# A change to a kernel

A Trainium2 kernel in raw Bass. Each change is traced through the code before it is run; then its result is given, and at the end why.

## The inputs

From the reference program:

~~~python
kernel_name = 'mk_metaformer_d1_conv_nhwc256_r2_303303'
~~~

The reference program's inputs, by name, type and shape:

~~~text
x: float32 [1, 64, 128, 128]
L0_conv_ln_w: float32 [64, 128, 128]
L0_conv_ln_b: float32 [64, 128, 128]
L0_conv_wq: float32 [128, 64]
L0_conv_wk: float32 [128, 64]
L0_conv_wv: float32 [128, 64]
L0_conv_wb: float32 [4, 64]
L0_conv_wg_w: float32 [128, 64]
L0_conv_wg_b: float32 [128]
L0_conv_wrep_w: float32 [64, 128]
L0_conv_wrep_b: float32 [64]
L0_ffn_Wg: float32 [128, 8]
L0_ffn_bg: float32 [8]
L0_ffn_W1: float32 [8, 128, 512]
L0_ffn_b1: float32 [8, 512]
L0_ffn_W2: float32 [8, 512, 128]
L0_ffn_b2: float32 [8, 128]
~~~

## The kernel

This version passes the check below. Parts that the changes do not touch are left out, as marked.

~~~python
from contextlib import ExitStack
import concourse.bass as bass
from concourse import mybir
P = 128
F32 = mybir.dt.float32
F32R = mybir.dt.float32r
F16 = mybir.dt.float16
I32 = mybir.dt.int32
ALU = mybir.AluOpType
ACT = mybir.ActivationFunctionType
AX_X = mybir.AxisListType.X
RSQRT_SEED = float(0x5F3759DF)
BIG = 3.0e38
class Chain:
    def __init__(self, engine, sem):
        self.engine, self.sem, self.count = engine, sem, 0
    def link(self, instruction):
        self.count += 1
        instruction.then_inc(self.sem, 1)
        self.engine.wait_ge(self.sem, self.count)
def wait(engine, sem, value):
    if isinstance(value, int) and value <= 0:
        return
    engine.wait_ge(sem, value)
def rsqrt(nc, chain, y, v, a, b):
    seed_bits = a.bitcast(I32)
    chain.link(nc.vector.tensor_scalar(seed_bits, v.bitcast(I32), 1, None, ALU.arith_shift_right))
    chain.link(nc.vector.tensor_scalar(y.bitcast(I32), seed_bits, -1.0, RSQRT_SEED, ALU.mult, ALU.add))
    for _ in range(3):
        chain.link(nc.vector.tensor_tensor(a, y, y, ALU.mult))
        chain.link(nc.vector.scalar_tensor_tensor(b, a, -0.5, v, ALU.mult, ALU.mult))
        chain.link(nc.vector.scalar_tensor_tensor(y, b, 1.5, y, ALU.add, ALU.mult))
def build(nc, x, ln_w, ln_b, wq, wk, wv, wb, wg_w, wg_b, wrep_w, wrep_b, Wg, bg, W1, b1, W2, b2, out):
    _, C, H, W = x.shape
    NH = wb.shape[0]
    HC = wq.shape[0]
    D = HC // NH
    HALF = H // 2
    R = 4
    UNITS = H // R
    NQ = R * W
    ROWSTATS = 6
    CH = 4
    CR = HALF // CH
    E, _, HID = W1.shape
    HB = HID // P
    TOKENS = C * H
    TILE = 256
    SLOT_TILES = TOKENS // TILE + E - 1
    TILES = 2 * SLOT_TILES
    ROW = W + 4
    IN_BUFS = 8
    YO_BUFS = 4
    B2_ROWS = 33
    WPIECE = E * HID // UNITS
    assert W == P and H == P and 2 * C == P and HC == P and UNITS % 2 == 0
    with ExitStack() as ctx:
        def sb(name, shape, dt=F32):
            return ctx.enter_context(nc.sbuf_tensor(name, shape, dt))
        def psum(name, shape=(P, 512), dt=F32):
            return ctx.enter_context(nc.psum_tensor(name, list(shape), dt))
        def sem(name):
            return ctx.enter_context(nc.semaphore(name))
# ... lines 64 to 88 left out
        bias_scale = sb("bias_scale", [P, 1])
# ... lines 90 to 102 left out
        before = sb("before", [P, P])
# ... lines 104 to 122 left out
        def sba(name, shape, dt=F32):
            return attention_memory.enter_context(nc.sbuf_tensor(name, shape, dt))
        x1 = sba("x1", [P, HALF, W])
        wraw = sba("wraw", [P, 4, 2, C])
        w4h = sba("w4h", [P, 4, P], F32R)
        w4l = sba("w4l", [P, 2, 4, P], F32R)
        wrep_raw = sba("wrep_raw", [C, HC])
        wrep_ordered = sba("wrep_ordered", [C, HC])
        wrepT = sba("wrepT", [P, P])
        wrep_h = sba("wrep_h", [P, P], F32R)
        wrep_l = sba("wrep_l", [P, P], F32R)
        bg_f = sba("bg_f", [P, HC])
        bg_h = sba("bg_h", [P, HC], F32R)
        bg_l = sba("bg_l", [P, HC], F32R)
        bias_rows = sba("bias_rows", [2 * NH, HALF * W])
        biasN = sba("biasN", [P, NH, P])
        xf = sba("xf", [P, NQ])
        xs = [sba(f"xs{p}", [P, NQ], F32R) for p in range(2)]
        qk = [[[sba(f"{n}{part}{p}", [P, NQ], F16) for p in range(2)] for part in "hl"] for n in "qk"]
        L = [sba(f"L{p}", [P, NH, R, P]) for p in range(2)]
        dve_square_junk = L[1][:].rearrange("p h i k -> p (h i k)")[:, 0:CR * W // 2]
        square_junk = L[0][:].rearrange("p h i k -> p (h i k)")[:, 0:CR * W // 2]
        lmin = [sba(f"lmin{p}", [P, NH * R]) for p in range(2)]
        ph = [sba(f"ph{p}", [P, NH * P], F16) for p in range(2)]
        pl = [sba(f"pl{p}", [P, NH * P], F16) for p in range(2)]
        vh = [sba(f"vh{p}", [P, R, NH, D + 1], F16) for p in range(2)]
        vl = [sba(f"vl{p}", [P, R, NH, D + 1], F16) for p in range(2)]
        gt = [sba(f"gt{p}", [P, R, HC]) for p in range(2)]
        turn = [sba(f"turn{k}", [P, 1]) for k in range(2)]
        rden = [sba(f"rden{k}", [P, 2, NH]) for k in range(2)]
        on = [sba(f"on{k}", [P, 2, HC]) for k in range(2)]
        og = [sba(f"og{p}", [P, R, HC]) for p in range(2)]
        w4 = og[0]
        ogT_h = sba("ogT_h", [P, NQ], F32R)
        ogT_l = sba("ogT_l", [P, NQ], F32R)
        attention_memory.close()
        def sbm(name, shape, dt=F32):
            return ctx.enter_context(nc.sbuf_tensor(name, shape, dt))
        pay = sbm("pay", [P, HALF, ROW])
        w_h = [sbm(f"w{n}_h", [P, E, HB, P], F16) for n in (1, 2)]
        w_l = [sbm(f"w{n}_l", [P, E, HB, P], F16) for n in (1, 2)]
        b2_parts = sbm("b2_parts", [B2_ROWS, E, HB, P], F32R)
        ones_x = sbm("ones_x", [B2_ROWS, P], F32R)
        rows_all = sbm("rows_all", [P, IN_BUFS, 2, ROW])
# ... lines 167 to 180 left out
        pos = [sbm(f"pos{k}", [P, HALF], I32) for k in range(2)]
        fx_h = [sbm(f"fx_h{p}", [P, TILE], F16) for p in range(2)]
        fx_l = [sbm(f"fx_l{p}", [P, TILE], F16) for p in range(2)]
        hh = [sbm(f"hh{p}", [P, HB, TILE], F16) for p in range(2)]
        hl = [sbm(f"hl{p}", [P, HB, TILE], F16) for p in range(2)]
        yo = [sbm(f"yo{b}", [P, 2, P]) for b in range(YO_BUFS)]
        pay_place = pay[:].bitcast(I32)[:, :, W + 1]
        row_place = [r.bitcast(I32) for r in rows_in]
        routed = [nc.dram_tensor(f"routed{k}", [SLOT_TILES * TILE, ROW], F32, kind="Internal").ap() for k in range(2)]
        expert_out = [nc.dram_tensor(f"expert_out{k}", [TOKENS + SLOT_TILES * TILE, W], F32, kind="Internal").ap() for k in range(2)]
        S = [psum(f"S{h}") for h in range(NH)]
        PT = [psum(f"PT{i}") for i in range(2)]
        A = psum("A")
        B = psum("B")
        AB = [A, B]
# ... lines 196 to 211 left out
        bias_copied = sem("bias_copied")
        bias_in = sem("bias_in")
        wrep_transposed = sem("wrep_transposed")
        wb_in = sem("wb_in")
        sums_ready = sem("sums_ready")
        wrep_reordered = sem("wrep_reordered")
        weights_ready = sem("weights_ready")
        xf_ready = sem("xf_ready")
        xs_high = sem("xs_high")
        xs_ready = sem("xs_ready")
        s_full = sem("s_full")
        qk_full = sem("qk_full")
        qk_high = sem("qk_high")
        qk_low = sem("qk_low")
        vg_full = sem("vg_full")
        vg_high = sem("vg_high")
        vg_low = sem("vg_low")
        norm_done = sem("norm_done")
        og_part = sem("og_part")
        ogt_low = sem("ogt_low")
        res_done = sem("res_done")
        logits_ready = sem("logits_ready")
        exp_done = sem("exp_done")
        pt_full = sem("pt_full")
        ph_ready = sem("ph_ready")
        pl_ready = sem("pl_ready")
        pv_done = sem("pv_done")
        rden_ready = sem("rden_ready")
        og_ready = sem("og_ready")
        ogt_full = sem("ogt_full")
        ogt_high = sem("ogt_high")
        oproj_done = sem("oproj_done")
        ffn_in = sem("ffn_in")
        small_in = sem("small_in")
        wsq_ready = sem("wsq_ready")
        b1_summing = sem("b1_summing")
        b1_summed = sem("b1_summed")
        dve_step2 = sem("dve_step2")
        wsq_summed = sem("wsq_summed")
        hscale_ready = sem("hscale_ready")
# ... lines 252 to 288 left out
        LEAD = 8
        def chunk(c):
            return slice(c * CR, (c + 1) * CR)
        block = ctx.enter_context(nc.Block())
        FIRST = 6
        LAST = UNITS + 3
        def attention_steps(step, engine):
            for s in range(FIRST):
                step(s, s % 2)
            with engine.Fori(FIRST // 2, UNITS // 2) as g:
                step(2 * g, 0)
                step(2 * g + 1, 1)
            for s in range(UNITS, LAST):
                step(s, s % 2)
        def unit(s, p, delay, operation, *args):
            u = s - delay
            if not isinstance(u, int) or 0 <= u < UNITS:
                operation(u, (p + delay) % 2, *args)
        def rows(u, p):
            if isinstance(u, int):
                return slice((u // 2) * R, (u // 2) * R + R)
            g0 = (u - p) * (R // 2)
            return bass.ds(g0, R)
        BODY = 8
        LOOPS = (5, 45, 77)
        def tile_steps(engine, step, extra=None):
            assert LOOPS[2] == TILES - 1 and all((b - a) % BODY == 0 for a, b in zip(LOOPS, LOOPS[1:]))
            e = None
# ... lines 317 to 328 left out
        def tile_stages(s):
            if not isinstance(s, int):
                return True, True, True, True
            return s + 1 < TILES, 0 <= s < TILES, 1 <= s <= TILES, s >= 2
        def tile_at(t):
            return slice(t, t + 1) if isinstance(t, int) else bass.ds(t, 1)
        def sent_count(b, t):
            return 32 * ((t - b) // YO_BUFS + 1) if t >= b else 0
        def expert_of(engine, table, t, step):
            return engine.value_load(table[0:1, tile_at(t)], min_val=0, max_val=(E - 1) * step)
        GROUPS = HALF // R
        def pool_rows(g):
            return 1 + g % 2
        def row_statistics(first, stop):
            for i in range(first, stop):
                last = nc.vector.bn_stats(rowstat[:, i, :], xt[:, i, :])
            return last
        def row_scales(chain, k, eps):
            me, ve = rowstat[:, k, 1], rowstat[:, k, 2]
            mo, vo = rowstat[:, k, 4], rowstat[:, k, 5]
            chain.link(nc.vector.tensor_tensor(mean[:, k], me, mo, ALU.add))
            chain.link(nc.vector.tensor_scalar(mean[:, k], mean[:, k], 0.5, None, ALU.mult))
            chain.link(nc.vector.tensor_tensor(tmp_a[:, k], me, mo, ALU.subtract))
            chain.link(nc.vector.scalar_tensor_tensor(tmp_a[:, k], tmp_a[:, k], 0.25, tmp_a[:, k], ALU.mult, ALU.mult))
            chain.link(nc.vector.tensor_tensor(tmp_b[:, k], ve, vo, ALU.add))
            chain.link(nc.vector.scalar_tensor_tensor(var[:, k], tmp_b[:, k], 1.0 / W, tmp_a[:, k], ALU.mult, ALU.add))
            chain.link(nc.vector.tensor_scalar(rstd2[:, k], var[:, k], eps, None, ALU.add))
            rsqrt(nc, chain, rstd[:, k], rstd2[:, k], tmp_a[:, k], tmp_b[:, k])
        def power_of_two(chain, scale, square, bits, bits2):
            chain.link(nc.vector.tensor_scalar(bits, square.bitcast(I32), 23, None, ALU.arith_shift_right))
            chain.link(nc.vector.tensor_scalar(bits2, bits, -125.0, None, ALU.add))
            chain.link(nc.vector.tensor_scalar(bits, bits2, 1, None, ALU.arith_shift_right))
            chain.link(nc.vector.tensor_scalar(bits2, bits, -1.0, 141.0, ALU.mult, ALU.add))
            chain.link(nc.vector.tensor_scalar(scale.bitcast(I32), bits2, 23, None, ALU.arith_shift_left))
        @block.sync
        def _(sp):
# ... lines 365 to 375 left out
            for n in range(2):
                sp.wait_ge(bias_copied, (n + 1) * HALF // R // 2)
                some = slice(n * HALF // 2, (n + 1) * HALF // 2)
                for f in range(2):
                    for h in range(NH):
                        sp.dma_start(biasN[f * C + some.start:f * C + some.stop, h, :],
                                     bias_rows[f * NH + h:f * NH + h + 1, :].rearrange(
                                         "o (i k) -> o i k", i=HALF)[:, some, :]).then_inc(bias_in, 16)
            sp.wait_ge(x1_ready, CH)
            sp.dma_start(w_raw[0][:].rearrange("p a r w -> p (a r w)").rearrange("p (e h) -> p e h", e=E),
# ... lines 386 to 388 left out
            for e in range(E):
                sp.dma_start(b1_sb[:, e, :], b1[e].rearrange("(b p) -> p b", p=P),
                             allow_slow_non_contiguous=True).then_inc(small_in, 16)
            sp.wait_ge(const_ready, 1)
            for row in (0, B2_ROWS - 1):
# ... lines 394 to 396 left out
            for k in range(2):
# ... lines 398 to 400 left out
                sp.dma_start(empty[:, :, W + 1:W + 2].bitcast(I32), dump_place[:].unsqueeze(2),
                             allow_slow_non_contiguous=True).then_inc(blanked, 16)
                sp.dma_start(empty[:, :, W + 2:ROW],
                             blank[:, W + 2:ROW].unsqueeze(1).broadcast_to([P, SLOT_TILES * TILE // P, 2])).then_inc(blanked, 16)
            routed_v = [r.rearrange("(t k p) w -> t p k w", k=2, p=P) for r in routed]
            outputs_v = [e[0:TOKENS].rearrange("(c f i) w -> f c i w", f=2, i=HALF) for e in expert_out]
            def sent_through(t):
                for b in range(YO_BUFS):
                    wait(sp, y_sent[b], sent_count(b, t))
            def load_rows(t):
                slot, n = divmod(t, SLOT_TILES)
                wait(sp, y_sent[t % YO_BUFS], sent_count(t % YO_BUFS, t - IN_BUFS))
                sp.dma_start(rows_in[t % IN_BUFS], routed_v[slot][n]).then_inc(rows_loaded[t % IN_BUFS], 16)
            LATER = SLOT_TILES + IN_BUFS
# ... lines 415 to 440 left out
        def _(pool):
# ... lines 442 to 446 left out
            for f in range(2):
                pool.dma_start(wb_sb[f * C:(f + 1) * C, f * NH:(f + 1) * NH], wb.rearrange("h c -> c h"),
                               allow_slow_non_contiguous=True).then_inc(wb_in, 16)
            chain.link(nc.gpsimd.memset(ones[:], 1.0))
            chain.link(nc.gpsimd.memset(bg_f[:], 0.0))
# ... lines 452 to 469 left out
            def copy_x1(u, p):
                if p == 0:
                    wait(pool, xs_ready, u)
                    nc.gpsimd.tensor_copy(xf[:].rearrange("p (r w) -> p r w", w=W), x1[:, rows(u, 0), :]).then_inc(xf_ready, 1)
            def low_x(u, p):
                hi = slice(p * C, (p + 1) * C)
                lo = slice((1 - p) * C, (2 - p) * C)
                pool.wait_ge(xs_high, u + 1)
                wait(pool, og_ready, 2 * (u - 2))
                nc.gpsimd.tensor_tensor(xs[p][lo], xf[hi], xs[p][hi], ALU.subtract).then_inc(xs_ready, 1)
            def gate(u, p, half):
                pool.wait_ge(norm_done, 2 * u + half + 1)
                if half == 0:
                    wait(pool, ogt_full, u - 1)
                    pool.wait_ge(xs_ready, min(u + 3, UNITS) if isinstance(u, int) else u + 3)
                k = slice(2 * half, 2 * half + 2)
                nc.gpsimd.tensor_tensor(og[p][:, k, :], gt[p][:, k, :], on[half][:], ALU.mult).then_inc(og_part, 1)
                pool.wait_ge(og_part, 2 * u + half + 1)
                nc.gpsimd.tensor_tensor(og[p][:, k, :], og[p][:, k, :], on[half][:], ALU.add).then_inc(og_ready, 1)
            def step(s, p):
                unit(s, p, 0, copy_x1)
                unit(s, p, 3, gate, 0)
                unit(s, p, 3, gate, 1)
                unit(s, p, 0, low_x)
# ... lines 494 to 503 left out
            def scatter_rows(k, i):
                pool.indirect_dma_start(routed[k], bass.IndirectOffsetOnAxis(ap=pos[k][:, i:i + 1], axis=0),
                                        pay[:, i, :], None).then_inc(scattered[k], 16)
            def send_rows(t):
                pool.wait_ge(y_ready, t + 1)
                if t + 2 < TILES:
                    pool.wait_ge(h_full, 2 * (t + 2) + 1)
                for k in range(2):
                    pool.indirect_dma_start(
                        expert_out[t // SLOT_TILES],
                        bass.IndirectOffsetOnAxis(ap=row_place[t % IN_BUFS][:, k, W + 1:W + 2], axis=0),
                        yo[t % YO_BUFS][:, k, :], None).then_inc(y_sent[t % YO_BUFS], 16)
            pool.wait_ge(meta_ready, 1)
            for i in range(HALF):
# ... lines 518 to 527 left out
        def _(act):
# ... lines 529 to 537 left out
            act.wait_ge(w_in, 12 * 16)
            nc.scalar.activation(wrep_ordered[:].rearrange("o (h c) -> o h c", h=NH),
                                 wrep_raw[:].rearrange("o (c h) -> o h c", h=NH), ACT.Copy).then_inc(wrep_reordered, 1)
            for n in range(3):
                chain.link(nc.scalar.activation(square_junk[:, 0:C], wraw[:, n, 0, :], ACT.Square,
# ... lines 543 to 547 left out
            for c in range(CH):
                act.wait_ge(x1_ready, c + 1)
                for k in range(2 if c < CH // 2 else 0):
                    last = nc.scalar.activation(square_junk.rearrange("p (r w) -> p r w", w=W),
                                                x1[:, c * CR + k * CR // 2:c * CR + (k + 1) * CR // 2, :],
                                                ACT.Square, accum_out=xsq[:, 2 * c + k:2 * c + k + 1])
                    if c == CH // 2 - 1 and k == 1:
                        last.then_inc(squares_ready, 1)
                    else:
                        chain.link(last)
                for n in range(c * (CR // R), (c + 1) * (CR // R)):
                    act.wait_ge(bias_done, n + 1)
                    nc.scalar.activation(bias_rows[:, n * NQ:(n + 1) * NQ], S[n % 4][0:2 * NH, :], ACT.Copy).then_inc(bias_copied, 1)
            def high_x(u, p):
                act.wait_ge(xf_ready, (u - p) // 2 + 1)
                wait(act, vg_full, 2 * (u - 1))
                hi = slice(p * C, (p + 1) * C)
                nc.scalar.activation(xs[p][hi], xf[hi], ACT.Copy).then_inc(xs_high, 1)
            def high_qk(u, p, n):
                act.wait_ge(qk_full, 2 * u + n + 1)
                if n == 0:
                    wait(act, s_full, 2 * (u - 1))
                nc.scalar.activation(qk[n][0][p][:], A[:], ACT.Copy).then_inc(qk_high, 1)
            def gate_and_high_v(u, p, half):
                act.wait_ge(vg_full, 2 * u + half + 1)
                wait(act, og_ready, 2 * (u - 2) + half + 1)
                av = A[:].rearrange("p (r s c) -> p r s c", r=2, s=2)
                nc.scalar.activation(gt[p][:, 2 * half:2 * half + 2, :], av[:, :, 1, :], ACT.Tanh, scale=0.5)
                nc.scalar.activation(vh[p][:, 2 * half:2 * half + 2, :, 0:D],
                                     av[:, :, 0, :].rearrange("p r (h d) -> p r h d", d=D), ACT.Copy).then_inc(vg_high, 1)
            def high_p(u, p, i):
                act.wait_ge(pt_full, 4 * u + i + 1)
                wait(act, pv_done, 4 * u + i - 1)
                nc.scalar.activation(ph[i % 2][:], PT[i % 2][:], ACT.Copy).then_inc(ph_ready, 1)
            def exponentials(u, p, h):
                act.wait_ge(logits_ready, 4 * u + h + 1)
                for i in range(R):
                    last = nc.scalar.activation(L[p][:, h, i, :], L[p][:, h, i, :], ACT.Exp, scale=-1.0,
                                                bias=lmin[p][:, h * R + i:h * R + i + 1])
                last.then_inc(exp_done, 1)
            def high_og(u, p):
                act.wait_ge(ogt_full, u + 1)
                wait(act, oproj_done, u)
                nc.scalar.activation(ogT_h[:], B[:], ACT.Copy).then_inc(ogt_high, 1)
            def step(s, p):
                unit(s, p, 2, exponentials, 3)
                unit(s, p, 1, gate_and_high_v, 0)
                unit(s, p, 2, high_p, 0)
                unit(s, p, 0, high_x)
                unit(s, p, 2, high_p, 1)
                unit(s, p, 1, gate_and_high_v, 1)
                unit(s, p, 3, high_og)
                unit(s, p, 1, exponentials, 0)
                unit(s, p, 0, high_qk, 0)
                unit(s, p, 1, exponentials, 1)
                unit(s, p, 0, high_qk, 1)
                unit(s, p, 2, high_p, 2)
                unit(s, p, 2, high_p, 3)
                unit(s, p, 1, exponentials, 2)
            attention_steps(step, act)
            for g in range(GROUPS):
                act.wait_ge(stage_T, g + 1)
                wait(act, lg_full, g - 1)
                nc.scalar.activation(xnT[g % 2], PT[g % 2][:], ACT.Copy).then_inc(xnT_ready, 1)
            act.wait_ge(gap_ready, 1)
            nc.scalar.activation(gate_e[:], key[:], ACT.Exp).then_inc(gate_exp, 1)
# ... lines 614 to 624 left out
            for n in range(2):
                nc.scalar.activation(w_h[n][:].rearrange("p e b d -> p (e b d)"), w_raw[n][:].rearrange("p a r w -> p (a r w)"),
                                     ACT.Copy, scale=hscale[:, n:n + 1]).then_inc(w_high, 1)
            def tile_step(s, m, _=None):
                tokens, first, second, weighting = tile_stages(s)
                q = m % 2
                if tokens:
                    t, p = s + 1, 1 - q
                    act.wait_ge(fxT_full, t + 1)
                    nc.scalar.activation(fx_h[p][:], AB[p][:, 0:TILE], ACT.Copy).then_inc(fx_high, 1)
                if first:
                    t, p = s, q
                    e = expert_of(act, b1_at, s, HB)
                    for pair in range(2):
                        act.wait_ge(h_full, 2 * t + pair + 1)
                        for k in range(2):
                            b = 2 * pair + k
# ... lines 642 to 644 left out
                if weighting:
                    t, p, b = s - 2, q, (m - 2) % YO_BUFS
                    wait(act, y_sent[b], sent_count(b, t - YO_BUFS) if isinstance(t, int) else (t - b) * (32 // YO_BUFS))
                    act.wait_ge(y_full, t + 1)
                    for k in range(2):
# ... lines 650 to 656 left out
        def _(dve):
# ... lines 658 to 703 left out
            chain.link(nc.vector.reciprocal(inv_scales[:, 0:3], scales[:, 0:3]))
            chain.link(nc.vector.tensor_scalar(bias_scale[:], scales[:, 0:1], scales[:, 1:2], float(D) ** 0.5, ALU.mult, ALU.mult))
            chain.link(nc.vector.tensor_scalar(logit_scale[:], inv_scales[:, 0:1], inv_scales[:, 1:2], -float(D) ** -0.5, ALU.mult, ALU.mult))
            dve.wait_ge(w_transposed, 1)
            for n in range(3):
                last = nc.vector.tensor_scalar(w4[:, n, :], PT[0][:, n * P:(n + 1) * P], scales[:, n:n + 1], None, ALU.mult)
            chain.link(nc.vector.tensor_copy(w4[:, 3, :], PT[0][:, 3 * P:4 * P]))
            chain.link(nc.vector.tensor_copy(w4h[:], w4[:]))
            for f in range(2):
                k = slice(f * C, (f + 1) * C)
                last = nc.vector.tensor_tensor(w4l[k, f], w4[k], w4h[k], ALU.subtract)
            chain.link(last)
            dve.wait_ge(wrep_transposed, 1)
            for f in range(2):
                last = nc.vector.tensor_scalar(wrepT[:, f * C:(f + 1) * C], PT[1][:, 0:C], inv_scales[:, 2:3], 0.5, ALU.mult, ALU.mult)
            chain.link(last)
            chain.link(nc.vector.tensor_copy(wrep_h[:], wrepT[:]))
            chain.link(nc.vector.tensor_tensor(wrep_l[:], wrepT[:], wrep_h[:], ALU.subtract))
            nc.vector.tensor_copy(turn[0][:], scales[:, 0:1]).then_inc(weights_ready, 1)
            def low_qk(u, p, n):
                dve.wait_ge(qk_high, 2 * u + n + 1)
                nc.vector.tensor_tensor(qk[n][1][p][:], A[:], qk[n][0][p][:], ALU.subtract).then_inc(qk_low, 1)
                if isinstance(u, int) and u == 0 and n == 1:
                    dve.wait_ge(bias_in, 2 * 2 * NH * 16)
                    chain.link(nc.vector.tensor_scalar(biasN[:], biasN[:], bias_scale[:, 0:1], None, ALU.mult))
            def low_v(u, p, half):
                dve.wait_ge(vg_high, 2 * u + half + 1)
                av = A[:].rearrange("p (r s c) -> p r s c", r=2, s=2)
                nc.vector.tensor_tensor(vl[p][:, 2 * half:2 * half + 2, :, 0:D],
                                        av[:, :, 0, :].rearrange("p r (h d) -> p r h d", d=D),
                                        vh[p][:, 2 * half:2 * half + 2, :, 0:D], ALU.subtract).then_inc(vg_low, 1)
            def low_p(u, p, i):
                dve.wait_ge(ph_ready, 4 * u + i + 1)
                nc.vector.tensor_tensor(pl[i % 2][:], PT[i % 2][:], ph[i % 2][:], ALU.subtract).then_inc(pl_ready, 1)
            def logits(u, p, h):
                if h % 2 == 0:
                    dve.wait_ge(s_full, 2 * u + h // 2 + 1)
                    if h == 0:
                        wait(dve, pt_full, 4 * (u - 1))
                    nc.vector.memset(turn[h // 2][:], 0.0)
                for i in range(R):
                    last = nc.vector.tensor_tensor_reduce(
                        out=L[p][:, h, i, :], in0=S[h][:, i * P:(i + 1) * P], in1=biasN[:, h, :],
                        scale=logit_scale[:, 0:1], scalar=BIG, op0=ALU.add, op1=ALU.min,
                        accum_out=lmin[p][:, h * R + i:h * R + i + 1])
                last.then_inc(logits_ready, 1)
            def normalise(u, p, half):
                dve.wait_ge(pv_done, 4 * u + 2 * half + 2)
                ov = B[:, 0:2 * NH * (D + 1)].rearrange("p (r h d) -> p r h d", r=2, h=NH)
                wait(dve, og_ready, 2 * u + half - 1)
                nc.vector.reciprocal(rden[half][:], ov[:, :, :, D]).then_inc(rden_ready, 1)
                dve.wait_ge(rden_ready, 2 * u + half + 1)
                nc.vector.tensor_tensor(on[half][:].rearrange("p r (h d) -> p r h d", d=D), ov[:, :, :, 0:D],
                                        rden[half][:].unsqueeze(3).broadcast_to([P, 2, NH, D]), ALU.mult).then_inc(norm_done, 1)
            def low_og(u, p):
                dve.wait_ge(ogt_high, u + 1)
                nc.vector.tensor_tensor(ogT_l[:], B[:], ogT_h[:], ALU.subtract).then_inc(ogt_low, 1)
            def residual(u, p):
                dve.wait_ge(oproj_done, u + 1)
                k = slice(p * C, (p + 1) * C)
                dst = xt[k, rows(u, p), :].rearrange("p r w -> p (r w)")
                nc.vector.scalar_tensor_tensor(dst, B[k, :], brep[k, 0:1], dst, ALU.add, ALU.add).then_inc(res_done, 1)
            def step(s, p):
                unit(s, p, 1, logits, 1)
                unit(s, p, 2, low_p, 0)
                unit(s, p, 2, low_p, 1)
                unit(s, p, 1, low_v, 1)
                unit(s, p, 3, low_og)
                unit(s, p, 1, logits, 2)
                unit(s, p, 0, low_qk, 0)
                unit(s, p, 3, residual)
                unit(s, p, 1, logits, 3)
                unit(s, p, 0, low_qk, 1)
                unit(s, p, 2, normalise, 0)
                unit(s, p, 2, low_p, 2)
                unit(s, p, 2, low_p, 3)
                unit(s, p, 0, logits, 0)
                unit(s, p, 2, normalise, 1)
                unit(s, p, 0, low_v, 0)
            def step_and_statistics(s, p):
                step(s, p)
                if isinstance(s, int) and UNITS <= s <= UNITS + 1:
                    complete = (s - 3 + 1) // 2 * R
                    dve.wait_ge(res_done, s - 2)
                    row_statistics(24 * (s - UNITS), min(24 * (s - UNITS + 1), complete))
# ... lines 789 to 794 left out
            chain.link(row_statistics(HALF - R, HALF))
            row_scales(chain, slice(0, HALF), 1e-5)
            nc.vector.tensor_copy(gtmp[:, 0:1], rstd[:, 0:1]).then_inc(rows_scaled, 1)
            for g in range(GROUPS):
                for i in range(g * R, (g + 1) * R - pool_rows(g)):
                    last = nc.vector.tensor_scalar(pay[:, i, 0:W], xt[:, i, :], mean[:, i:i + 1], rstd[:, i:i + 1],
                                                   ALU.subtract, ALU.mult)
                last.then_inc(xn_ready, 1)
            dve.wait_ge(bgate_spread, 1)
# ... lines 804 to 810 left out
            for k in range(2):
# ... lines 812 to 816 left out
                if k == 0:
                    chain.link(nc.vector.scalar_tensor_tensor(lg[:], oh[0][:], -BIG, lg[:], ALU.mult, ALU.add))
            nc.vector.tensor_tensor(key[:], top[1][:], top[0][:], ALU.subtract).then_inc(gap_ready, 1)
            def route(k):
                src, dst, other = oh[k], r_b, picked
# ... lines 822 to 827 left out
                assert src is picked
                nc.vector.tensor_tensor(r_b[:], picked[:], oh[k][:], ALU.subtract).then_inc(totals_ready, 1)
                dve.wait_ge(totals_ready, k + 1)
                dve.wait_ge(totals_summed, 2 * k + 2)
# ... lines 832 to 849 left out
            def expert_table(k, inclusive):
                chain.link(nc.vector.memset(tile_expert[:], 0.0))
                for e in range(E - 1):
                    chain.link(nc.vector.tensor_scalar(tile_cmp[:], tile_no[:], inclusive[0:1, e:e + 1], None, ALU.is_ge))
                    chain.link(nc.vector.tensor_tensor(tile_expert[:], tile_expert[:], tile_cmp[:], ALU.add))
                mine = slice(k * SLOT_TILES, (k + 1) * SLOT_TILES)
                chain.link(nc.vector.tensor_scalar(w_at[:, mine], tile_expert[:], float(HID), None, ALU.mult))
                nc.vector.tensor_scalar(b1_at[:, mine], tile_expert[:], float(HB), None, ALU.mult).then_inc(table_ready, 1)
                dve.wait_ge(table_ready, k + 1)
            inclusive = route(0)
# ... lines 860 to 877 left out
            chain.link(nc.vector.reciprocal(inv_hscale[:, 0:3], hscale[:, 0:3]))
            nc.vector.tensor_scalar(y_scale[:], inv_hscale[:, 1:2], inv_hscale[:, 2:3], None, ALU.mult).then_inc(hscale_ready, 1)
            dve.wait_ge(hscale_ready, 1)
            chain.link(nc.vector.tensor_scalar(b2_row[:], b2_row[:], hscale[0:B2_ROWS, 1:2], hscale[0:B2_ROWS, 2:3], ALU.mult, ALU.mult))
# ... lines 882 to 886 left out
            for n in range(2):
                dve.wait_ge(w_high, n + 1)
                nc.vector.scalar_tensor_tensor(w_l[n][:].rearrange("p e b d -> p (e b d)"),
                                               w_raw[n][:].rearrange("p a r w -> p (a r w)"), hscale[:, n:n + 1],
                                               w_h[n][:].rearrange("p e b d -> p (e b d)"), ALU.mult, ALU.subtract).then_inc(w_split, 1)
            dve.wait_ge(scattered[0], 16 * HALF)
            nc.vector.tensor_copy(pay[:, :, W], weight[1][:]).then_inc(meta_ready, 1)
            def tile_step(s, m, _=None):
                tokens, first, second, weighting = tile_stages(s)
                q = m % 2
                if tokens:
                    t, p = s + 1, 1 - q
                    dve.wait_ge(fx_high, t + 1)
                    nc.vector.tensor_tensor(fx_l[p][:], AB[p][:, 0:TILE], fx_h[p][:], ALU.subtract).then_inc(fx_ready, 1)
                if first:
                    t, p = s, q
                    for pair in range(2):
                        b = slice(2 * pair, 2 * pair + 2)
                        dve.wait_ge(gelu_done, 2 * t + pair + 1)
                        nc.vector.tensor_scalar(hh[p][:, b, :], hf[p][:, b, :], hscale[:, 2:3], None, ALU.mult).then_inc(hh_ready, 1)
                        dve.wait_ge(hh_ready, 2 * t + pair + 1)
                        nc.vector.scalar_tensor_tensor(hl[p][:, b, :], hf[p][:, b, :], hscale[:, 2:3], hh[p][:, b, :],
                                                       ALU.mult, ALU.subtract).then_inc(hl_ready, 1)
            dve.wait_ge(table_ready, 2)
            def add_first(g, j):
                if j == 0:
                    dve.wait_ge(y0_in, 32 * g + 32)
                k = bass.ds(g * CR + j * R, R)
                nc.vector.scalar_tensor_tensor(xt[:, k, :], shared[:, k, :], y_scale[:, 0:1], xt[:, k, :],
                                               ALU.mult, ALU.add).then_inc(y0_added, 1)
# ... lines 917 to 923 left out
        def _(pe):
# ... lines 925 to 931 left out
            pe.wait_ge(rowvar_ready, 1)
            nc.tensor.matmul(B[:, 0:1], ones[:], gstat[:, 0:1], start=True, stop=True).then_inc(rowvar_summed, 1)
            pe.wait_ge(wb_in, 32)
            for n in range(HALF // R):
                if n % (CR // R) == 0:
                    pe.wait_ge(x1_ready, n // (CR // R) + 1)
                if n == HALF // R - 3:
                    pe.wait_ge(sums_ready, 1)
                    nc.tensor.matmul(B[:, 0:4], ones[:], sums[:, 0:4], start=True, stop=True).then_inc(squares_summed, 1)
                wait(pe, bias_copied, n - 3)
                nc.tensor.matmul(S[n % 4][0:2 * NH, :], wb_sb[:], x1[:, n * R:(n + 1) * R, :].rearrange("p r w -> p (r w)"),
                                 start=True, stop=True).then_inc(bias_done, 1)
            pe.wait_ge(weights_ready, 1)
            def project_qk(u, p, n):
                if n == 0:
                    wait(pe, vg_low, 2 * u)
                    pe.wait_ge(xs_ready, u + 1)
                else:
                    pe.wait_ge(qk_low, 2 * u + 1)
                nc.tensor.matmul(A[:], w4h[:, n, :], xs[p][:], start=True, stop=False)
                nc.tensor.matmul(A[:], w4l[:, p, n, :], xs[p][:], start=False, stop=True).then_inc(qk_full, 1)
            def project_vg(u, p, half):
                if half == 0:
                    pe.wait_ge(qk_low, 2 * u + 2)
                else:
                    pe.wait_ge(vg_low, 2 * u + 1)
                av = A[:].rearrange("p (r s c) -> p r s c", r=2, s=2)
                flags = dict(skip_group_check=True)
                for r in range(2):
                    i = 2 * half + r
                    xi = xs[p][:, i * P:(i + 1) * P]
                    nc.tensor.matmul(A[:, r * 256:(r + 1) * 256], xi, w4h[:, 2:4, :], start=r == 0, stop=False, **flags)
                    nc.tensor.matmul(A[:, r * 256:(r + 1) * 256], xi, w4l[:, p, 2:4, :], start=False, stop=False, **flags)
                for part in (bg_h, bg_l):
                    last = nc.tensor.matmul(av[:, :, 1, :], ones_r[:], part[:].unsqueeze(1).broadcast_to([P, 2, P]),
                                            start=False, stop=part is bg_l, **flags)
                last.then_inc(vg_full, 1)
            def scores(u, p, pair):
                if pair == 0:
                    pe.wait_ge(qk_low, 2 * u + 2)
                wait(pe, logits_ready, 4 * (u - 1) + 2 * pair + 2)
                (q_h, q_l), (k_h, k_l) = ([part[p] for part in qk[n]] for n in range(2))
                for i in range(R):
                    c = slice(i * P, (i + 1) * P)
                    for m, (a, b) in enumerate(((q_h, k_h), (q_h, k_l), (q_l, k_h))):
                        for h in (2 * pair, 2 * pair + 1):
                            d = slice(h * D, (h + 1) * D)
                            last = nc.tensor.matmul(S[h][:, c], a[d, c], b[d, c], start=m == 0, stop=m == 2)
                last.then_inc(s_full, 1)
            def transpose_p(u, p, i):
                if i == 0:
                    pe.wait_ge(exp_done, 4 * u + 4)
                wait(pe, pl_ready, 4 * u + i - 1)
                for h in range(NH):
                    last = nc.tensor.transpose(PT[i % 2][:, h * P:(h + 1) * P], L[p][:, h, i, :], identity[:])
                last.then_inc(pt_full, 1)
            def values(u, p, i):
# ... lines 989 to 993 left out
                if i == 2:
                    pe.wait_ge(norm_done, 2 * u + 1)
                for h in range(NH):
                    k = slice(h * P, (h + 1) * P)
                    o = ((i % 2) * NH + h) * (D + 1)
                    dst = B[:, o:o + D + 1]
                    nc.tensor.matmul(dst, ph[i % 2][:, k], vh[p][:, i, h, :], start=True, stop=False)
                    nc.tensor.matmul(dst, ph[i % 2][:, k], vl[p][:, i, h, :], start=False, stop=False)
                    last = nc.tensor.matmul(dst, pl[i % 2][:, k], vh[p][:, i, h, :], start=False, stop=True)
                last.then_inc(pv_done, 1)
            def transpose_og(u, p):
                pe.wait_ge(og_ready, 2 * u + 2)
                for i in range(R):
                    last = nc.tensor.transpose(B[:, i * P:(i + 1) * P], og[p][:, i, :], identity[:])
                last.then_inc(ogt_full, 1)
            def project_out(u, p):
                pe.wait_ge(ogt_low, u + 1)
                nc.tensor.matmul(B[:], wrep_h[:], ogT_h[:], start=True, stop=False)
                nc.tensor.matmul(B[:], wrep_h[:], ogT_l[:], start=False, stop=False)
                nc.tensor.matmul(B[:], wrep_l[:], ogT_h[:], start=False, stop=True).then_inc(oproj_done, 1)
            def step(s, p):
                unit(s, p, 0, project_qk, 0)
                unit(s, p, 2, transpose_p, 2)
                unit(s, p, 3, project_out)
                unit(s, p, 0, project_qk, 1)
                unit(s, p, 2, values, 0)
                unit(s, p, 2, transpose_p, 3)
                unit(s, p, 2, values, 1)
                unit(s, p, 0, scores, 0)
                unit(s, p, 2, values, 2)
                unit(s, p, 0, project_vg, 0)
                unit(s, p, 2, values, 3)
                unit(s, p, 1, transpose_p, 0)
                unit(s, p, 1, transpose_p, 1)
                unit(s, p, 0, project_vg, 1)
                unit(s, p, 2, transpose_og)
                unit(s, p, 0, scores, 1)
            attention_steps(step, pe)
            pe.wait_ge(res_done, UNITS)
            pe.wait_ge(small_in, 16 * (E + 4))
            nc.tensor.matmul(B[:, E:2 * E], ones[0:1, :], bgate_row[:], start=True, stop=True).then_inc(bgate_spread, 1)
            def transpose_rows(g):
                pe.wait_ge(xn_ready, g + 1)
                pe.wait_ge(xn_pooled, g + 1)
                wait(pe, xnT_ready, g - 1)
                for i in range(R):
                    last = nc.tensor.transpose(PT[g % 2][:, i * P:(i + 1) * P], pay[:, g * R + i, 0:W], identity[:])
                last.then_inc(stage_T, 1)
            def gate_logits(g):
                pe.wait_ge(xnT_ready, g + 1)
                for i in range(R):
                    n = g * R + i
                    last = nc.tensor.matmul(S[2][:, n * E:(n + 1) * E], xnT[g % 2][:, i * P:(i + 1) * P], wg_sb[:],
                                            start=True, stop=True)
                last.then_inc(lg_full, 1)
# ... lines 1049 to 1053 left out
            for k in range(2):
                pe.wait_ge(totals_ready, k + 1)
                nc.tensor.matmul(B[:, 0:E], before[:], picked[:, HALF - 1, :], start=True, stop=True).then_inc(totals_summed, 1)
                nc.tensor.matmul(B[:, E:2 * E], ones[:], picked[:, HALF - 1, :], start=True, stop=True).then_inc(totals_summed, 1)
            pe.wait_ge(wsq_ready, 1)
            nc.tensor.matmul(A[:, 0:2], ones[:], wsq[:], start=True, stop=True).then_inc(wsq_summed, 1)
            pe.wait_ge(b1_summing, 1)
            nc.tensor.matmul(B[:, 0:1], ones[:], b1_sum[:], start=True, stop=True).then_inc(b1_summed, 1)
            b2_flat = b2_parts[:].rearrange("o e b d -> o (e b d)")
            w1_h, w1_l, w2_h, w2_l = (w[:].rearrange("p e b d -> p (e b d)") for w in (w_h[0], w_l[0], w_h[1], w_l[1]))
            def tile_step(s, m, e_second=None):
                tokens, first, second, weighting = tile_stages(s)
                q = m % 2
                e_first = None
                if tokens:
                    t, p, b = s + 1, 1 - q, (m + 1) % IN_BUFS
                    pe.wait_ge(rows_loaded[b], 16 * (t // IN_BUFS + 1) if isinstance(t, int) else (t - b) * (16 // IN_BUFS) + 16)
                    for k in range(2):
                        last = nc.tensor.transpose(AB[p][:, k * P:(k + 1) * P], rows_in[b][:, k, 0:W], identity[:])
# ... lines 1073 to 1106 left out
INPUTS = ["x", "L0_conv_ln_w", "L0_conv_ln_b", "L0_conv_wq", "L0_conv_wk", "L0_conv_wv", "L0_conv_wb", "L0_conv_wg_w",
          "L0_conv_wg_b", "L0_conv_wrep_w", "L0_conv_wrep_b", "L0_ffn_Wg", "L0_ffn_bg", "L0_ffn_W1", "L0_ffn_b1",
          "L0_ffn_W2", "L0_ffn_b2"]
def kernel(**inputs):
# ... lines 1111 to 1115 left out
    for name in INPUTS:
        a = np.ascontiguousarray(inputs[name])
        arrays[f"in_{name}"] = a
        args.append(nc.dram_tensor(f"in_{name}", a.shape, mybir.dt.from_np(a.dtype), kind="ExternalInput").ap())
    out = nc.dram_tensor("out", list(inputs["x"].shape), F32, kind="ExternalOutput").ap()
# ... lines 1121 to 1124 left out
~~~

## The check

Each version is built for the chip and then run in the instruction-level simulator with its race detector on. The run must end, and the outputs must be finite and agree with the reference within bounds. A version can fail by a data race, a semaphore race, a deadlock, NaN or inf, wrong values, a read of memory that it has not written, or a refusal by the build. The simulator fills memory that was never written with NaN and refuses most reads of bytes that still belong to an earlier tile.

## Change 1, to the kernel above

~~~diff
--- before.py
+++ after.py
@@ -129,8 +129,6 @@
         wrep_raw = sba("wrep_raw", [C, HC])
         wrep_ordered = sba("wrep_ordered", [C, HC])
         wrepT = sba("wrepT", [P, P])
-        wrep_h = sba("wrep_h", [P, P], F32R)
-        wrep_l = sba("wrep_l", [P, P], F32R)
         bg_f = sba("bg_f", [P, HC])
         bg_h = sba("bg_h", [P, HC], F32R)
         bg_l = sba("bg_l", [P, HC], F32R)
@@ -138,7 +136,7 @@
         biasN = sba("biasN", [P, NH, P])
         xf = sba("xf", [P, NQ])
         xs = [sba(f"xs{p}", [P, NQ], F32R) for p in range(2)]
-        qk = [[[sba(f"{n}{part}{p}", [P, NQ], F16) for p in range(2)] for part in "hl"] for n in "qk"]
+        qk = [[sba(f"{n}{p}", [P, NQ]) for p in range(2)] for n in "qk"]
         L = [sba(f"L{p}", [P, NH, R, P]) for p in range(2)]
         dve_square_junk = L[1][:].rearrange("p h i k -> p (h i k)")[:, 0:CR * W // 2]
         square_junk = L[0][:].rearrange("p h i k -> p (h i k)")[:, 0:CR * W // 2]
@@ -153,8 +151,7 @@
         on = [sba(f"on{k}", [P, 2, HC]) for k in range(2)]
         og = [sba(f"og{p}", [P, R, HC]) for p in range(2)]
         w4 = og[0]
-        ogT_h = sba("ogT_h", [P, NQ], F32R)
-        ogT_l = sba("ogT_l", [P, NQ], F32R)
+        ogT = sba("ogT", [P, NQ])
         attention_memory.close()
         def sbm(name, shape, dt=F32):
             return ctx.enter_context(nc.sbuf_tensor(name, shape, dt))
@@ -221,14 +218,12 @@
         xs_ready = sem("xs_ready")
         s_full = sem("s_full")
         qk_full = sem("qk_full")
-        qk_high = sem("qk_high")
-        qk_low = sem("qk_low")
+        qk_ready = sem("qk_ready")
         vg_full = sem("vg_full")
         vg_high = sem("vg_high")
         vg_low = sem("vg_low")
         norm_done = sem("norm_done")
         og_part = sem("og_part")
-        ogt_low = sem("ogt_low")
         res_done = sem("res_done")
         logits_ready = sem("logits_ready")
         exp_done = sem("exp_done")
@@ -239,7 +234,7 @@
         rden_ready = sem("rden_ready")
         og_ready = sem("og_ready")
         ogt_full = sem("ogt_full")
-        ogt_high = sem("ogt_high")
+        ogt_ready = sem("ogt_ready")
         oproj_done = sem("oproj_done")
         ffn_in = sem("ffn_in")
         small_in = sem("small_in")
@@ -563,11 +558,11 @@
                 wait(act, vg_full, 2 * (u - 1))
                 hi = slice(p * C, (p + 1) * C)
                 nc.scalar.activation(xs[p][hi], xf[hi], ACT.Copy).then_inc(xs_high, 1)
-            def high_qk(u, p, n):
+            def copy_qk(u, p, n):
                 act.wait_ge(qk_full, 2 * u + n + 1)
                 if n == 0:
                     wait(act, s_full, 2 * (u - 1))
-                nc.scalar.activation(qk[n][0][p][:], A[:], ACT.Copy).then_inc(qk_high, 1)
+                nc.scalar.activation(qk[n][p][:], A[:], ACT.Copy).then_inc(qk_ready, 1)
             def gate_and_high_v(u, p, half):
                 act.wait_ge(vg_full, 2 * u + half + 1)
                 wait(act, og_ready, 2 * (u - 2) + half + 1)
@@ -585,10 +580,10 @@
                     last = nc.scalar.activation(L[p][:, h, i, :], L[p][:, h, i, :], ACT.Exp, scale=-1.0,
                                                 bias=lmin[p][:, h * R + i:h * R + i + 1])
                 last.then_inc(exp_done, 1)
-            def high_og(u, p):
+            def copy_og(u, p):
                 act.wait_ge(ogt_full, u + 1)
                 wait(act, oproj_done, u)
-                nc.scalar.activation(ogT_h[:], B[:], ACT.Copy).then_inc(ogt_high, 1)
+                nc.scalar.activation(ogT[:], B[:], ACT.Copy).then_inc(ogt_ready, 1)
             def step(s, p):
                 unit(s, p, 2, exponentials, 3)
                 unit(s, p, 1, gate_and_high_v, 0)
@@ -596,11 +591,11 @@
                 unit(s, p, 0, high_x)
                 unit(s, p, 2, high_p, 1)
                 unit(s, p, 1, gate_and_high_v, 1)
-                unit(s, p, 3, high_og)
+                unit(s, p, 3, copy_og)
                 unit(s, p, 1, exponentials, 0)
-                unit(s, p, 0, high_qk, 0)
+                unit(s, p, 0, copy_qk, 0)
                 unit(s, p, 1, exponentials, 1)
-                unit(s, p, 0, high_qk, 1)
+                unit(s, p, 0, copy_qk, 1)
                 unit(s, p, 2, high_p, 2)
                 unit(s, p, 2, high_p, 3)
                 unit(s, p, 1, exponentials, 2)
@@ -717,15 +712,7 @@
             for f in range(2):
                 last = nc.vector.tensor_scalar(wrepT[:, f * C:(f + 1) * C], PT[1][:, 0:C], inv_scales[:, 2:3], 0.5, ALU.mult, ALU.mult)
             chain.link(last)
-            chain.link(nc.vector.tensor_copy(wrep_h[:], wrepT[:]))
-            chain.link(nc.vector.tensor_tensor(wrep_l[:], wrepT[:], wrep_h[:], ALU.subtract))
             nc.vector.tensor_copy(turn[0][:], scales[:, 0:1]).then_inc(weights_ready, 1)
-            def low_qk(u, p, n):
-                dve.wait_ge(qk_high, 2 * u + n + 1)
-                nc.vector.tensor_tensor(qk[n][1][p][:], A[:], qk[n][0][p][:], ALU.subtract).then_inc(qk_low, 1)
-                if isinstance(u, int) and u == 0 and n == 1:
-                    dve.wait_ge(bias_in, 2 * 2 * NH * 16)
-                    chain.link(nc.vector.tensor_scalar(biasN[:], biasN[:], bias_scale[:, 0:1], None, ALU.mult))
             def low_v(u, p, half):
                 dve.wait_ge(vg_high, 2 * u + half + 1)
                 av = A[:].rearrange("p (r s c) -> p r s c", r=2, s=2)
@@ -755,9 +742,6 @@
                 dve.wait_ge(rden_ready, 2 * u + half + 1)
                 nc.vector.tensor_tensor(on[half][:].rearrange("p r (h d) -> p r h d", d=D), ov[:, :, :, 0:D],
                                         rden[half][:].unsqueeze(3).broadcast_to([P, 2, NH, D]), ALU.mult).then_inc(norm_done, 1)
-            def low_og(u, p):
-                dve.wait_ge(ogt_high, u + 1)
-                nc.vector.tensor_tensor(ogT_l[:], B[:], ogT_h[:], ALU.subtract).then_inc(ogt_low, 1)
             def residual(u, p):
                 dve.wait_ge(oproj_done, u + 1)
                 k = slice(p * C, (p + 1) * C)
@@ -768,12 +752,9 @@
                 unit(s, p, 2, low_p, 0)
                 unit(s, p, 2, low_p, 1)
                 unit(s, p, 1, low_v, 1)
-                unit(s, p, 3, low_og)
                 unit(s, p, 1, logits, 2)
-                unit(s, p, 0, low_qk, 0)
                 unit(s, p, 3, residual)
                 unit(s, p, 1, logits, 3)
-                unit(s, p, 0, low_qk, 1)
                 unit(s, p, 2, normalise, 0)
                 unit(s, p, 2, low_p, 2)
                 unit(s, p, 2, low_p, 3)
@@ -947,12 +928,12 @@
                     wait(pe, vg_low, 2 * u)
                     pe.wait_ge(xs_ready, u + 1)
                 else:
-                    pe.wait_ge(qk_low, 2 * u + 1)
+                    pe.wait_ge(qk_ready, 2 * u + 1)
                 nc.tensor.matmul(A[:], w4h[:, n, :], xs[p][:], start=True, stop=False)
                 nc.tensor.matmul(A[:], w4l[:, p, n, :], xs[p][:], start=False, stop=True).then_inc(qk_full, 1)
             def project_vg(u, p, half):
                 if half == 0:
-                    pe.wait_ge(qk_low, 2 * u + 2)
+                    pe.wait_ge(qk_ready, 2 * u + 2)
                 else:
                     pe.wait_ge(vg_low, 2 * u + 1)
                 av = A[:].rearrange("p (r s c) -> p r s c", r=2, s=2)
@@ -968,15 +949,14 @@
                 last.then_inc(vg_full, 1)
             def scores(u, p, pair):
                 if pair == 0:
-                    pe.wait_ge(qk_low, 2 * u + 2)
+                    pe.wait_ge(qk_ready, 2 * u + 2)
                 wait(pe, logits_ready, 4 * (u - 1) + 2 * pair + 2)
-                (q_h, q_l), (k_h, k_l) = ([part[p] for part in qk[n]] for n in range(2))
+                q, k = (qk[n][p] for n in range(2))
                 for i in range(R):
                     c = slice(i * P, (i + 1) * P)
-                    for m, (a, b) in enumerate(((q_h, k_h), (q_h, k_l), (q_l, k_h))):
-                        for h in (2 * pair, 2 * pair + 1):
-                            d = slice(h * D, (h + 1) * D)
-                            last = nc.tensor.matmul(S[h][:, c], a[d, c], b[d, c], start=m == 0, stop=m == 2)
+                    for h in (2 * pair, 2 * pair + 1):
+                        d = slice(h * D, (h + 1) * D)
+                        last = nc.tensor.matmul(S[h][:, c], q[d, c], k[d, c], start=True, stop=True)
                 last.then_inc(s_full, 1)
             def transpose_p(u, p, i):
                 if i == 0:
@@ -1007,10 +987,8 @@
                     last = nc.tensor.transpose(B[:, i * P:(i + 1) * P], og[p][:, i, :], identity[:])
                 last.then_inc(ogt_full, 1)
             def project_out(u, p):
-                pe.wait_ge(ogt_low, u + 1)
-                nc.tensor.matmul(B[:], wrep_h[:], ogT_h[:], start=True, stop=False)
-                nc.tensor.matmul(B[:], wrep_h[:], ogT_l[:], start=False, stop=False)
-                nc.tensor.matmul(B[:], wrep_l[:], ogT_h[:], start=False, stop=True).then_inc(oproj_done, 1)
+                pe.wait_ge(ogt_ready, u + 1)
+                nc.tensor.matmul(B[:], wrepT[:], ogT[:], start=True, stop=True).then_inc(oproj_done, 1)
             def step(s, p):
                 unit(s, p, 0, project_qk, 0)
                 unit(s, p, 2, transpose_p, 2)
~~~

### Trace

1. Hunks in order.
 - `wrep_h` and `wrep_l` are dropped.
 - `qk` goes from eight F16 `[P, NQ]` tiles to four F32 tiles.
 - `ogT_h`/`ogT_l` become one F32 `ogT`.
 - Semaphores `qk_high`, `qk_low`, `ogt_low`, `ogt_high` become `qk_ready` and `ogt_ready`.
 - ScalarE: `high_qk` becomes `copy_qk`, `high_og` becomes `copy_og`; the three step calls are renamed.
 - VectorE: the two `wrep` splits go, `low_qk` goes whole, `low_og` goes, with three step calls.
 - TensorE: waits renamed in `project_qk`, `project_vg`, `scores`; `scores` makes one fp32 matmul per head and row; `project_out` makes one fp32 matmul from `wrepT` and `ogT`.

2. Space. The `qk` tiles were 8 × 512 × 2 = 8192 bytes a partition and are now 4 × 512 × 4 = 8192. `wrep_h`/`wrep_l` release 1024 bytes and the `ogT` pair releases 2048. The attention region shrinks by 3 KiB, so it still fits. Later `sbm` tensors overlay that region, whose own tensors now lie at shifted places; several of their early writers are in unprinted lines, so nothing is claimed of them.

3. `qk` hand-off, unit 0. `project_qk(0, 0, 0)` fills A and raises `qk_full` to 1. `copy_qk` waits for 1, reads A, raises `qk_ready` to 1. `project_qk(0, 0, 1)` waits `qk_ready >= 2 * 0 + 1`, so A is rewritten after the copy completed. `copy_qk(..., 1)` raises it to 2, and both `project_vg` half 0 and `scores` pair 0 wait for 2. One engine raises `qk_ready`, in order. For u = 10 the values are 21 and 22; for the last unit, 31, they are 63 and 64. These waits agree with the increments.

4. Could `copy_qk` overwrite a tile that `scores` still reads? The buffer is chosen by parity, so unit 2 reuses unit 0's. `wait(act, s_full, 2 * (u - 1))` gives 2 for u = 2, which is unit 0's two pairs done. n = 1 follows on the same queue behind that wait. Closed.

5. Operand legality. In `scores`, `q[d, c]` and `k[d, c]` are F32 on 32 partitions beginning at 0, 32, 64 or 96, with F32 output into `S[h]`. Each head has its own bank, so different row tiles do not share a bank. The kernel already makes an fp32 matmul from `wb_sb` and `x1`. With `start=True, stop=True` for each 128-column slice, no later matmul accumulates, so clearing bits of the rest of the bank harms no finished data. Legal on the printed lines.

6. Output projection. `copy_og` waits `ogt_full >= u + 1` and, before rewriting `ogT`, `oproj_done >= u`. `project_out` waits `ogt_ready >= u + 1`, so the copy has finished reading B before the matmul overwrites it. `wrepT` is written by two VectorE instructions, then `chain.link(last)` waits, and only afterwards is `weights_ready` raised, on which TensorE waits. The single B group feeds `residual` through `oproj_done`. Nothing is lost with `low_og` but its own reads.

7. Could the removed VectorE waits have closed a cycle, or does the new order make one? In a step TensorE issues `project_qk 0`, `transpose_p 2`, `project_out`, `project_qk 1`. ScalarE runs `copy_og`, `exponentials 0`, `copy_qk 0`, `exponentials 1`, `copy_qk 1`. `exponentials 1` needs `logits 1`, the first VectorE item of the step, which depends on scores of the former step. `scores` pair 0 then needs `qk_ready` 2u + 2. No cycle appears.

8. What else went with `low_qk`? Its waits and writes are: `dve.wait_ge(qk_high, 2 * u + n + 1)`, the low halves, and, for u = 0 and n = 1, `dve.wait_ge(bias_in, 2 * 2 * NH * 16)` followed by `chain.link(nc.vector.tensor_scalar(biasN[:], biasN[:], bias_scale[:, 0:1], None, ALU.mult))`. The first is no longer needed. The last two concern `biasN`, which remains in use. Does the diff put them elsewhere? No added line names `bias_in`, `biasN` or `bias_scale`.

9. Who writes `biasN`? SyncE issues `sp.dma_start(biasN[...], bias_rows[...]).then_inc(bias_in, 16)`, 2 × 2 × 4 = 16 transfers, so `bias_in` ends at 256; the removed wait was for exactly that (NH is 4, as P = HC = NH · D shows). Who reads it? `logits` passes `in1=biasN[:, h, :]`.

10. Is the first read ordered by another path? `logits(0, 0, 0)` waits on `s_full >= 1` (`wait(dve, pt_full, -4)` emits nothing). `s_full` comes from `scores`, behind `qk_ready`, `xs_ready` and `weights_ready`. That chain may prove `bias_copied`, which releases SyncE to issue the DMAs, but nothing in it follows their completion. SyncE's own queue does not help either: by the Trainium skill's DMA page, data is known to have landed only once the full semaphore count has arrived. No other printed line waits on `bias_in`. The `bias_rows` source and the DMA write of `biasN` therefore run unordered against VectorE's read, for all four heads of unit 0 and after.

11. Would the values survive even if the DMA landed early? `logits` computes with `scale=logit_scale` = −1/(scale_q · scale_k · √D) over the score plus `biasN`. The bias needed `bias_scale` = scale_q · scale_k · √D to cancel that. Without the multiplication the bias is shrunk by that factor, so the attention weights are off as well. This is a second fault, certain, but visible only at the end.

12. Ranking. The unordered DMA write against the VectorE read of `biasN` is met at unit 0, needs no particular schedule to be unordered, and precedes the output comparison. If the tile were read before the DMA lands, unwritten bytes would be read, but that depends on timing. The missing bias scaling stands behind as wrong values. The forecast is a data race on `biasN`.

Verdict before the run: it fails with a data race (chance of passing: 3 in 100).

### Result

The version failed with a data race.

~~~text
RaceCondition: Single-core race (core 0)
READ(biasN) without proper synchronization with prior op WRITE(biasN) that updates bias_in to 16, but this READ only waited on bias_in >= 0. The prior op is SDMA packets on HWDGE queue of SP (qSPDynamicHW) engines 0,1,2,3,4,5,6,7,8,9,10,11,12,13,14,15 (#20 on engine 0).
Prior Instruction I-73 :  SP DMACopy wait:S[bias_copied]>=8 out=[dt.float32@biasN_set:[[512, 32], [1, 1], [1, 128]]] in=[dt.float32@bias_rows_set:[[8192, 1], [128, 32], [1, 128]]] queue=qSPDynamicHW mode=Copy oob_is_err=True cce_op=AluOpType.bypass single_packet=False ant_dge_precooked=False  update:S[bias_in]+=16
Current Instruction I-3688 : DVE TENSOR_TENSOR_REDUCE_ADD_MIN out=[dt.float32@L0_set:[[2048, 128], [1, 128]], dt.float32@lmin0_set:[[16, 128], [1, 1]]] in=[dt.float32@S0_set:[[512, 128], [1, 128]], dt.float32@biasN_set:[[512, 128], [1, 128]], 300000000000000000000000000000000000000, dt.float32@logit_scale_set:[[1, 128], [1, 1]]] isa_opcode=174 verify=True op_name=TENSOR_TENSOR_REDUCE_ADD_MIN rd1_en=True subdim=0 shape=CustomDveShape.TTSS imm2=0.0 row=2 perf_max=0 stateful=False 
~~~

## Trying a fix

Steps 8 to 11 found it: the 16 DMAs from `bias_rows` raise `bias_in` to 256, but I-3688 waited for 0 after `low_qk` was removed. The repair must restore both that wait and the `bias_scale` multiplication before `logits(0, 0, 0)`, the first reader of `biasN`.

~~~diff
--- before.py
+++ after.py
@@ -728,4 +728,7 @@
                     if h == 0:
                         wait(dve, pt_full, 4 * (u - 1))
+                        if isinstance(u, int) and u == 0:
+                            dve.wait_ge(bias_in, 2 * 2 * NH * 16)
+                            chain.link(nc.vector.tensor_scalar(biasN[:], biasN[:], bias_scale[:, 0:1], None, ALU.mult))
                     nc.vector.memset(turn[h // 2][:], 0.0)
                 for i in range(R):
~~~

The full count of 256 puts all 16 DMA writes before the in-place scaling, and `chain.link` completes that before any reduction reads `biasN`. It is emitted once, in step 0, and SyncE's transfers need nothing from attention, so no cycle follows. No space is added. The remaining risk is a fault that the race hid: shifted `sbm` overlays in left-out lines, or the new fp32 matmuls. The printed handshakes agree, so passing is likely. Chance of passing: 88 in 100.

The patched version passed the check.

The run confirms that the full wait and the scaling, placed before `logits(0, 0, 0)` reads `biasN`, cure the fault; the patched version was not run on a chip. The wait answers the reported race; the scaling restores the values, and no run tested it alone. Both are emitted once and restore only the branch of `low_qk` for `u == 0` and `n == 1`. The fp32 matmuls stay, and the low halves of `qk` are not brought back. The run reported no fault from shifted `sbm` overlays; naming them was a guess at left-out lines. No other printed line needs mending.

## Why change 1 failed

The Trainium skill's DMA page gives the rule: a DMA's data is known to have landed only when the full semaphore count has arrived.

Before the change, `low_qk(0, 0, 1)` stood before `logits` 0 in VectorE's first step, and its wait protected every later read on that queue. A chip could be harmed too, because VectorE may read bytes not yet landed (not run).

The trace in hindsight. Steps 8 to 10 decided it: the waits of the removed block were listed, then the readers of `biasN`.

- **Step 10, false in part:** "The `bias_rows` source and the DMA write of `biasN` therefore run unordered against VectorE's read". The write of `biasN` is unordered. But `logits` does not read `bias_rows`, and the DMAs' read of it is ordered after ScalarE's writes by `bias_copied`.
- **Step 6, false in its last sentence:** besides its reads, `low_og` wrote `ogT_l` and raised `ogt_low`. The diff removes every printed use of both, so the conclusion is not harmed.
- **Step 9, weak basis:** `P = HC = NH · D` does not give 4; the message's `biasN` row of 512 over P = 128 does.
- **Step 11, guess:** "shrunk" needs the product of scales and √D above 1, and the scales' values are not printed. The missing multiplication is real, but its effect alone was not run. The patched version restores it.

The failing run settles that no left-out line orders the read. It does not settle steps 5 to 7 by itself; the patched version keeps those lines and passed the simulator.

To carry over. When a change removes a function that has become needless, list every wait and write in its body, one-time branches such as `u == 0` included, and find, for each buffer still read elsewhere, the line that now makes the wait and the write which its readers need (here the wait for the DMAs and the scaling).
